# A change to a kernel

A Trainium2 kernel in Tile for eight cores. Each change is traced through the code before it is run; then its result is given, and at the end why.

## The inputs

From the reference program:

~~~python
kernel_name = 'mk_conv_seq_d2_conv_nchw512_3912d8'
~~~

The reference program's inputs, by name, type and shape, before any split over the cores:

~~~text
x: bfloat16 [8, 512, 32, 32]
L0_conv_Wq: bfloat16 [512, 512]
L0_conv_bq: bfloat16 [512]
L0_conv_Wk: bfloat16 [512, 512]
L0_conv_bk: bfloat16 [512]
L0_conv_Wv: bfloat16 [512, 512]
L0_conv_bv: bfloat16 [512]
L0_conv_Wo: bfloat16 [512, 512]
L0_conv_bo: bfloat16 [512]
L0_conv_Wsp: bfloat16 [8, 512]
L0_conv_bsp: bfloat16 [8]
L0_conv_Wse1: bfloat16 [32, 512]
L0_conv_bse1: bfloat16 [32]
L0_conv_Wse2: bfloat16 [512, 32]
L0_conv_bse2: bfloat16 [512]
L0_conv_gamma: bfloat16 [512]
L0_conv_beta: bfloat16 [512]
L1_conv_PE: bfloat16 [32, 32, 32]
L1_conv_Wq: bfloat16 [256, 512]
L1_conv_bq: bfloat16 [256]
L1_conv_Wk: bfloat16 [256, 512]
L1_conv_bk: bfloat16 [256]
L1_conv_Wv: bfloat16 [512, 512]
L1_conv_bv: bfloat16 [512]
L1_conv_W1: bfloat16 [512, 512]
L1_conv_b1: bfloat16 [512]
L1_conv_W2: bfloat16 [512, 512]
L1_conv_b2: bfloat16 [512]
~~~

## The kernel

This version passes the check below.

~~~python
import math
from contextlib import ExitStack
import ml_dtypes
import numpy as np
from concourse import bass, mybir
from concourse.libnrt import PhysicalAddress, get_dma_mask_from_physical, logical_to_physical_core_id
BF = mybir.dt.bfloat16
F32 = mybir.dt.float32
AF = mybir.ActivationFunctionType
OP = mybir.AluOpType
AX = mybir.AxisListType
NT = 8
CT = 4
H = 8
def input_shard_spec():
    return {"x": (("core_a", "core_b", "hbm"), None, None, None)}
def _pool_tables():
    n = np.arange(1024)
    r, c = n // 32, n % 32
    pm = np.zeros((1024, 49), np.float32)
    up = np.zeros((49, 1024), np.float32)
    for i in range(7):
        r0, r1 = math.floor(i * 32 / 7), math.ceil((i + 1) * 32 / 7)
        for j in range(7):
            c0, c1 = math.floor(j * 32 / 7), math.ceil((j + 1) * 32 / 7)
            pm[(r >= r0) & (r < r1) & (c >= c0) & (c < c1), i * 7 + j] = 1.0
    cell = (r * 7 // 32) * 7 + (c * 7 // 32)
    up[cell, n] = 1.0
    return pm, up
SCALE0 = 0.125
SCALE1 = 1.0 / math.sqrt(32.0)
def send_piece(tc, cc, sem, dst_ap, src_ap, first, stores):
    for arm in tc.SwitchCoreId([mybir.EngineType.Pool, mybir.EngineType.SP], n=256):
        rank = arm.logical % 8
        if rank == 0:
            if first:
                cc.wait_entry_barrier(synchronizes=dst_ap(None))
            inc = 0
            for r in range(1, 8):
                src = logical_to_physical_core_id(arm.logical + r, arm.node_id_4, trn_type="TRN2")
                inc += bin(get_dma_mask_from_physical(src, arm.pa.phys)).count("1")
            cc.wait_inc(sem, inc, acquire=dst_ap(None))
            stores()
        else:
            dst = logical_to_physical_core_id(arm.logical - rank, arm.node_id_4, trn_type="TRN2")
            pa = PhysicalAddress.from_phys(dst, node_id=arm.node_id_4)
            cc.remote_dma(dst_ap(rank), src_ap, remote_sem=sem, pid=pa.pnc, routing_id=pa.rid,
                          dma_engine_mask=get_dma_mask_from_physical(arm.pa.phys, dst))
def kernel(tc, ins, outs):
    nc = tc.nc
    out = outs[0]
    pm_np, up_np = _pool_tables()
    pm_d = nc.inline_tensor(np.ascontiguousarray(pm_np.reshape(8, 128, 49).transpose(1, 0, 2)), name="pm_tab")
    up_d = nc.inline_tensor(up_np.astype(ml_dtypes.bfloat16), name="up_tab")
    id_d = nc.inline_tensor(np.eye(128).astype(ml_dtypes.bfloat16), name="id_tab")
    hm_np = np.zeros((128, 2), np.float32)
    for i in range(2):
        hm_np[(np.arange(128) % 64) // 32 == i, i] = 1.0
    hmask_d = nc.inline_tensor(hm_np, name="hmask_tab")
    def mm(*a, **k):
        return tc.keep_in_program_order(nc.tensor.matmul(*a, **k))
    def pin(inst, on=True):
        return tc.keep_in_program_order(inst) if on else inst
    def trn(*a):
        return tc.keep_in_program_order(nc.tensor.transpose(*a))
    with ExitStack() as es:
        cp = es.enter_context(tc.sbuf_pool(name="const", bufs=1))
        ep = es.enter_context(tc.sbuf_pool(name="epool", bufs=14))
        sp = es.enter_context(tc.sbuf_pool(name="small", bufs=2))
        ps_av = es.enter_context(tc.psum_pool(name="ps_av", bufs=1))
        ps0 = ExitStack()
        ps_s = ps0.enter_context(tc.psum_pool(name="ps_s0", bufs=2))
        ps_pj = ps0.enter_context(tc.psum_pool(name="ps_pj", bufs=2))
        def slot(dt=F32):
            return ps_s.tile([128, 2, 512] if dt == F32 else [128, 4, 512], dt, tag="s", name="s")
        bsrc = ["pj"]
        flip = [0]
        def bank(dt=F32):
            shape = [128, 1, 512] if dt == F32 else [128, 2, 512]
            if bsrc[0] == "pj":
                return ps_pj.tile(shape, dt, tag="pj", name="pj")
            if bsrc[0] == "av":
                flip[0] ^= 1
                return ps_av.tile(shape, dt, tag=f"av{flip[0]}", name="pj")
            return slot(dt)
        def accs():
            return [ps_av.tile([128, 512], F32, tag=f"av{j}", name=f"av{j}") for j in range(2)]
        xs = cp.tile([128, CT, 1024], BF, name="xs", tag="tx")
        xin = ins["x"].rearrange("b (t p) h w -> p (b t) (h w)", p=128)
        for t in range(CT):
            (nc.sync if t % 2 == 0 else nc.scalar).dma_start(out=xs[:, t, :], in_=xin[:, t, :])
        wse1 = cp.tile([32, 512], BF, name="wse1")
        nc.sync.dma_start(out=wse1[:], in_=ins["L0_conv_Wse1"][:, :])
        ident = cp.tile([128, 128], BF, name="ident")
        nc.scalar.dma_start(out=ident[:], in_=id_d[:, :])
        wse2 = cp.tile([128, CT, 32], BF, name="wse2")
        nc.scalar.dma_start(out=wse2[:], in_=ins["L0_conv_Wse2"].rearrange("(t p) j -> p t j", p=128))
        wT = {}
        for nm in ["L0_conv_Wq", "L0_conv_Wk", "L0_conv_Wv", "L0_conv_Wo", "L1_conv_Wq", "L1_conv_Wk",
                   "L1_conv_Wv", "L1_conv_W1", "L1_conv_W2"]:
            ro = ins[nm].shape[0]
            w = cp.tile([128, CT, ro], BF, name="wT_" + nm, tag="tw_" + nm)
            nc.sync.dma_start_transpose(out=w[:, :, :], in_=ins[nm][:, :])
            wT[nm] = w
        col = {}
        vcols = {}
        def load_vecs(tag, vecs):
            n = sum(k for _, k in vecs)
            vrow = cp.tile([n, 128], BF, name="vrow" + tag)
            o = 0
            for name, k in vecs:
                if k == 2:
                    for c in range(2):
                        for d in range(2):
                            nc.gpsimd.dma_start(out=vrow[o:o + 2, d * 64 + c * 32:d * 64 + c * 32 + 32],
                                                in_=ins[name].rearrange("(k c d e) -> c d k e", k=2, c=2, d=2)[c, d])
                else:
                    nc.gpsimd.dma_start(out=vrow[o:o + k, :], in_=ins[name].rearrange("(k p) -> k p", p=128))
                col[name] = (tag, o)
                o += k
            return vrow
        def turn_vecs(tag, vrow):
            n = vrow.shape[0]
            p = bank(BF)
            trn(p[:, 0, 0:n], vrow[:, :], ident[0:n, 0:n])
            vcols[tag] = cp.tile([128, n], F32, name="vcol" + tag)
            nc.vector.tensor_copy(vcols[tag][:], p[:, 0, 0:n])
        def vc(name, t, k=1):
            tag, o = col[name]
            return vcols[tag][:, o + t:o + t + k]
        def vcd(name, t):
            tag, o = col[name]
            return vcols[tag][:, bass.ds(t + o, 1)]
        vrow_a = load_vecs("a", [("L0_conv_bse2", 4), ("L0_conv_bq", 4), ("L0_conv_bk", 4)])
        bse1 = cp.tile([32, 1], BF, name="bse1")
        nc.gpsimd.dma_start(out=bse1[:], in_=ins["L0_conv_bse1"].rearrange("(p f) -> p f", f=1))
        wsp = cp.tile([8, 512], BF, name="wsp")
        nc.gpsimd.dma_start(out=wsp[:], in_=ins["L0_conv_Wsp"][:, :])
        rows = cp.tile([1, 512 * 2 + 8], BF, name="rows")
        nc.gpsimd.dma_start(out=rows[:, 1024:1032], in_=ins["L0_conv_bsp"].rearrange("(o f) -> o f", o=1))
        pm = cp.tile([128, NT, 49], F32, name="pm", tag="toT")
        nc.gpsimd.dma_start(out=pm[:], in_=pm_d[:, :, :])
        up = cp.tile([49, 1024], BF, name="up")
        nc.gpsimd.dma_start(out=up[:], in_=up_d[:, :])
        vrow_b = load_vecs("b", [("L0_conv_bv", 4), ("L0_conv_gamma", 4), ("L0_conv_beta", 4), ("L1_conv_b1", 4),
                                 ("L1_conv_b2", 4), ("L1_conv_bq", 2), ("L1_conv_bk", 2)])
        for i, nm in enumerate(["L0_conv_bo", "L1_conv_bv"]):
            nc.gpsimd.dma_start(out=rows[:, 512 * i:512 * (i + 1)], in_=ins[nm].rearrange("(o f) -> o f", o=1))
        hmask = cp.tile([128, 2], F32, name="hmask")
        nc.gpsimd.dma_start(out=hmask[:], in_=hmask_d[:, :])
        k1 = cp.tile([128, 2, 1024], BF, name="k1")
        def load_pe():
            for t in range(2):
                for j in range(4):
                    nc.gpsimd.dma_start(out=k1[32 * j:32 * j + 32, t, :], in_=ins["L1_conv_PE"].rearrange("d h w -> d (h w)"))
        load_pe()
        ones = cp.tile([1, 128], BF, name="ones")
        nc.vector.memset(ones[:], 1.0)
        onesc = cp.tile([128, 1], F32, name="onesc")
        nc.vector.memset(onesc[:], 1.0)
        e8 = cp.tile([1, 128], BF, name="e8")
        nc.vector.memset(e8[:], 0.0)
        nc.vector.memset(e8[:, 8:9], 1.0)
        xpow = cp.tile([128, 1], F32, name="xpow")
        nc.vector.memset(xpow[:], -0.5)
        mrow = cp.tile([128, 1024], BF, name="mrow")
        mv = cp.tile([128, CT, 128], BF, name="mv")
        psum_x = cp.tile([128, CT], F32, name="psum_x")
        xf = cp.tile([128, CT, 1024], BF, name="xf", tag="txf")
        for t in range(CT):
            nc.vector.tensor_scalar(xf[:, t, :], xs[:, t, :], 1.0, 0.0, OP.mult, OP.add, accum_out=psum_x[:, t:t + 1])
        w_ps = slot(BF)
        for t in range(CT):
            trn(w_ps[:, 0, t * 32:(t + 1) * 32], wse1[:, t * 128:(t + 1) * 128], ident[0:32, 0:32])
        for t in range(CT):
            trn(w_ps[0:32, 2, t * 128:(t + 1) * 128], wse2[:, t, :], ident[:, :])
        wse1T = cp.tile([128, CT, 32], BF, name="wse1T")
        nc.scalar.copy(wse1T[:], w_ps[:, 0, 0:128].rearrange("p (t k) -> p t k", t=CT))
        wse2T = cp.tile([32, 512], BF, name="wse2T")
        nc.scalar.copy(wse2T[:], w_ps[0:32, 2, :])
        turn_vecs("a", vrow_a)
        w3_ps = slot(BF)
        for t in range(CT):
            trn(w3_ps[:, 0, t * 8:t * 8 + 8], wsp[:, t * 128:(t + 1) * 128], ident[0:8, 0:8])
        wspT = cp.tile([128, CT, 8], BF, name="wspT")
        nc.scalar.copy(wspT[:], w3_ps[:, 0, 0:32].rearrange("p (t k) -> p t k", t=CT))
        pooled = cp.tile([128, CT], BF, name="pooled")
        nc.vector.tensor_scalar(pooled[:], psum_x[:], 1.0 / 1024, None, OP.mult)
        h_ps = slot()
        for t in range(CT):
            mm(h_ps[0:32, 0, 0:1], wse1T[:, t, :], pooled[:, t:t + 1], start=t == 0, stop=t == CT - 1)
        h1 = cp.tile([32, 1], BF, name="h1")
        nc.vector.tensor_scalar(h1[:], h_ps[0:32, 0, 0:1], bse1[:], 0.0, OP.add, OP.max)
        for t in range(CT):
            mm(h_ps[:, 1, t:t + 1], wse2T[:, t * 128:(t + 1) * 128], h1[:], start=True, stop=True)
        cw = cp.tile([128, CT], F32, name="cw")
        nc.vector.tensor_tensor(cw[:], h_ps[:, 1, 0:CT], vc("L0_conv_bse2", 0, 4), OP.add)
        nc.scalar.activation(cw[:], cw[:], AF.Tanh, scale=0.5)
        nc.vector.tensor_scalar(cw[:], cw[:], 0.5, 0.5, OP.mult, OP.add)
        for t in (0, 3, 1, 2):
            if t == 3:
                nc.scalar.activation(xf[:, t, :], xs[:, t, :], AF.Copy, scale=cw[:, t:t + 1])
            else:
                nc.vector.tensor_scalar(xf[:, t, :], xs[:, t, :], cw[:, t:t + 1], None, OP.mult)
        sp_ps = slot()
        for n in range(NT):
            for t in range(CT):
                mm(sp_ps[:, 0, n * 8:n * 8 + 8], xs[:, t, n * 128:(n + 1) * 128], wspT[:, t, :],
                   start=(n == 0 and t == 0), stop=False, skip_group_check=True)
        for n in range(NT):
            mm(sp_ps[:, 0, n * 8:n * 8 + 8], ones[:, 0:128], rows[:, 1024:1032], start=False, stop=True, skip_group_check=True)
        th = cp.tile([128, 64], F32, name="th")
        nc.scalar.activation(th[:], sp_ps[:, 0, 0:64], AF.Tanh, scale=0.5)
        mgb = cp.tile([49, 8], BF, name="mgb")
        mtok = cp.tile([128, NT, H], F32, name="mtok")
        minv = cp.tile([128, NT, H], F32, name="minv")
        def mask_cells():
            p = bank()
            for n in range(NT):
                mm(p[0:49, 0, 0:8], pm[:, n, :], th[:, n * 8:n * 8 + 8], start=n == 0, stop=n == NT - 1)
            nc.vector.tensor_scalar(mgb[:], p[0:49, 0, 0:8], 0.0, None, OP.is_gt)
        def mask_tokens():
            p = bank()
            for n in range(NT):
                mm(p[:, 0, n * 8:n * 8 + 8], up[:, n * 128:(n + 1) * 128], mgb[:], start=True, stop=True)
            nc.vector.tensor_copy(mtok[:], p[:, 0, 0:64].rearrange("p (n h) -> p n h", n=NT))
            nc.vector.tensor_copy(v0[:, :, :, 64:65], mtok[:].unsqueeze(3))
            nc.vector.tensor_scalar(minv[:], mtok[:], -1.0, 1.0, OP.mult, OP.add)
        def mask_rows():
            nc.vector.memset(mrow[:], 1.0)
            for c in range(2):
                p = bank()
                mm(p[0:8, 0, :], mgb[:], up[:, c * 512:(c + 1) * 512], start=True, stop=True)
                nc.vector.tensor_scalar(mrow[0:8, c * 512:(c + 1) * 512], p[0:8, 0, :], -1.0, 1.0, OP.mult, OP.add)
        qk0 = cp.tile([128, 2, CT, 1024], BF, name="qk0", tag="tqk0")
        q0, k0 = qk0[:, 0], qk0[:, 1]
        v01 = cp.tile([128, NT * H * 65 + NT * 512], BF, name="v01", tag="tv01")
        v0 = v01[:, 0:NT * H * 65].rearrange("p (m h d) -> p m h d", m=NT, h=H)
        v1 = v01[:, NT * H * 65:].rearrange("p (m c) -> p m c", m=NT)
        est = cp.tile([128, 16, 2, 512], BF, name="est", tag="tbig")
        X1 = cp.tile([128, CT, 1024], BF, name="X1")
        qz = cp.tile([128, 2, 2, 1024], BF, name="qz")
        oT = cp.tile([128, CT, 1024], BF, name="oT", tag="toT")
        u9 = cp.tile([128, 512], BF, name="u9")
        bvb = cp.tile([128, 512], BF, name="bvb")
        wqk1 = {}
        dens = cp.tile([128, 128], F32, name="dens")
        denall = dens[:, 0:64].rearrange("p (a t j n) -> p a t j n", a=2, t=CT, j=2)
        tot0 = dens[:, 64:96].rearrange("p (h m j) -> p h m j", h=CT, m=4)
        sum1 = dens[:, 96:128].rearrange("p (h m j) -> p h m j", h=CT, m=4)
        sum0 = cp.tile([128, CT, 4, 2, 2], F32, name="sum0")
        def hsl(a):
            return slice(a * 512, (a + 1) * 512)
        def proj0(p, b, dst, w, bn, t, c, act=False):
            for ct in range(CT):
                mm(p[:, b, :], wT[w][:, ct, t * 128:(t + 1) * 128], xf[:, ct, hsl(c)], start=ct == 0, stop=ct == CT - 1)
            yield
            if act:
                nc.scalar.activation(dst[:, t, hsl(c)], p[:, b, :], AF.Identity, bias=vc(bn, t))
            else:
                nc.vector.tensor_scalar(dst[:, t, hsl(c)], p[:, b, :], vc(bn, t), None, OP.add)
        def q_0(p, b, t, c, act=False):
            return proj0(p, b, q0, "L0_conv_Wq", "L0_conv_bq", t, c, act)
        def k_0(p, b, t, c, act=False):
            return proj0(p, b, k0, "L0_conv_Wk", "L0_conv_bk", t, c, act)
        def v_0(p, b, m):
            for ct in range(CT):
                mm(p[:, b, :], xf[:, ct, m * 128:(m + 1) * 128], wT["L0_conv_Wv"][:, ct, :], start=ct == 0, stop=ct == CT - 1)
            yield
            mb = mtok[:, m, :].unsqueeze(2).to_broadcast([128, H, 64])
            nc.vector.tensor_tensor(v0[:, m, :, 0:64], p[:, b, :].rearrange("p (h d) -> p h d", h=H), mb, OP.mult)
            vdone.add(m)
        vdone = set()
        def mean_rows(p, b):
            xmean = cp.tile([128, CT], BF, name="xmean")
            nc.vector.tensor_tensor(xmean[:], pooled[:], cw[:], OP.mult)
            for t in range(CT):
                for ct in range(CT):
                    mm(p[:, b, t:t + 1], wT["L0_conv_Wv"][:, ct, t * 128:(t + 1) * 128], xmean[:, ct:ct + 1],
                       start=ct == 0, stop=ct == CT - 1)
            yield
            nc.vector.memset(mv[:], 0.0)
            for t in range(CT):
                for j in range(2):
                    nc.vector.tensor_copy(mv[64 * j:64 * j + 64, t, 2 * t + j:2 * t + j + 1], p[64 * j:64 * j + 64, b, t:t + 1])
                nc.vector.tensor_copy(mv[:, t, 8:9], vc("L0_conv_bv", t))
        def u_rows(p, b):
            for ct in range(CT):
                mm(p[:, b, :], mv[:, ct, :], wT["L0_conv_Wo"][:, ct, :], start=ct == 0, stop=False)
            mm(p[:, b, :], e8[:], rows[:, 0:512], start=False, stop=True)
            yield
            nc.vector.tensor_copy(u9[:], p[:, b, :])
        def bv_rows(p, b):
            mm(p[:, b, :], ones[:, 0:128], rows[:, 512:1024], start=True, stop=True)
            yield
            nc.vector.tensor_copy(bvb[:], p[:, b, :])
        def prep_l1():
            for nm in ("L1_conv_Wq", "L1_conv_Wk"):
                w = cp.tile([128, CT, 256], BF, name="wp_" + nm)
                src = wT[nm][:].rearrange("p t (k c d e) -> p t k c d e", k=2, c=2, d=2)
                dst = w[:].rearrange("p t (k d c e) -> p t k d c e", k=2, c=2, d=2)
                for t in range(CT):
                    for k in range(2):
                        for c in range(2):
                            nc.gpsimd.tensor_copy(dst[:, t, k, :, c, :], src[:, t, k, c, :, :])
                wqk1[nm] = w
            start_qk()
        def start_qk():
            for t in range(2):
                for i in range(2):
                    nc.vector.tensor_scalar(qz[:, t, i, :], k1[:, t, :], vc("L1_conv_bq", t), hmask[:, i:i + 1], OP.add, OP.mult)
                nc.vector.tensor_scalar(k1[:, t, :], k1[:, t, :], vc("L1_conv_bk", t), None, OP.add)
        at = {}
        atT = {}
        yn = {}
        def half_tiles(a):
            at[a] = cp.tile([128, 4, 512], BF, name=f"at{a}", tag="tat")
            atT[a] = cp.tile([128, CT, 512], BF, name=f"atT{a}", tag=f"tatT{a}")
            yn[a] = cp.tile([128, 4, 512], BF, name=f"yn{a}", tag="tyn")
        def s_0(u):
            a, t, m = u
            s = slot()
            ms = slice(m * 128, (m + 1) * 128)
            for j in range(2):
                mm(s[:, j, :], k0[64 * j:64 * j + 64, t, ms], q0[64 * j:64 * j + 64, t, hsl(a)], start=True, stop=True)
            e = ep.tile([128, 2, 512], BF, tag="e", name="e")
            nc.scalar.activation(e[:], s[:], AF.Exp, scale=SCALE0)
            return e
        def av_0(a, t, m, e, av):
            for n in range(4):
                for j in range(2):
                    mm(av[j][:, n * 65:n * 65 + 65], e[:, j, n * 128:(n + 1) * 128], v0[:, m, 2 * t + j, :],
                       start=(m == 0 and n == 0), stop=m == NT - 1, skip_group_check=True)
        def fin_0(a, t, av):
            den = denall[:, a, t]
            mi = minv[:, 4 * a:4 * a + 4, 2 * t:2 * t + 2].rearrange("p n h -> p h n")
            mk = mtok[:, 4 * a:4 * a + 4, 2 * t:2 * t + 2].rearrange("p n h -> p h n")
            avv = [av[j][:, 0:260].rearrange("p (n d) -> p n d", n=4) for j in range(2)]
            r = sp.tile([128, 2, 4], F32, tag="r", name="r")
            for j in range(2):
                nc.vector.tensor_tensor(den[:, j], avv[j][:, :, 64], mi[:, j], OP.add)
            nc.vector.reciprocal(r[:], den)
            nc.vector.tensor_tensor(r[:], r[:], mk, OP.mult)
            for j in range(2):
                h = 2 * t + j
                nc.vector.tensor_tensor(at[a][:, :, h * 64:(h + 1) * 64], avv[j][:, :, 0:64],
                                        r[:, j].unsqueeze(2).to_broadcast([128, 4, 64]), OP.mult)
        def tr_at(p, b, a, t):
            for n in range(4):
                trn(p[:, b, n * 128:(n + 1) * 128], at[a][:, n, t * 128:(t + 1) * 128], ident[:])
            yield
            pin(nc.vector.tensor_copy(atT[a][:, t, :], p[:, b, :]), a == 1)
        def wo_ln(p, b, a, n):
            ns = slice((4 * a + n) * 128, (4 * a + n + 1) * 128)
            y = p[:, b, :]
            mm(y, mrow[:, ns], u9[:], start=True, stop=False, skip_group_check=True)
            for ct in range(CT):
                mm(y[:, ct * 128:(ct + 1) * 128], xf[:, ct, ns], ident[:], start=False, stop=False, skip_group_check=True)
            for ct in range(CT):
                if ct == CT - 1 and a == 1:
                    yield
                mm(y, atT[a][:, ct, n * 128:(n + 1) * 128], wT["L0_conv_Wo"][:, ct, :], start=False, stop=ct == CT - 1, skip_group_check=True)
            yield
            yield from norm(y, yn[a][:, n, :], a == 1)
        def norm(y, dst, on=False):
            st = sp.tile([128, 6], F32, tag="st", name="st")
            pin(nc.vector.bn_stats(st[:], y), on)
            mvv = sp.tile([128, 2], F32, tag="mvv", name="mvv")
            pin(nc.vector.bn_aggr(mvv[:], st[:]), on)
            rs = sp.tile([128, 1], F32, tag="rs", name="rs")
            pin(nc.vector.tensor_scalar(rs[:], mvv[:, 1:2], 1e-5, None, OP.add), on)
            nc.gpsimd.tensor_tensor(rs[:], rs[:], xpow[:], OP.pow)
            yield
            pin(nc.vector.tensor_scalar(dst, y, mvv[:, 0:1], rs[:], OP.subtract, OP.mult), on)
        def tr_x1(p, b, a, ct):
            for n in range(4):
                trn(p[:, b, n * 128:(n + 1) * 128], yn[a][:, n, ct * 128:(ct + 1) * 128], ident[:])
            yield
            pin(nc.vector.tensor_scalar(X1[:, ct, hsl(a)], p[:, b, :], vc("L0_conv_gamma", ct), vc("L0_conv_beta", ct), OP.mult, OP.add), a == 1)
        def proj1(p, b, nm, t, c):
            for ct in range(CT):
                mm(p[:, b, :], wqk1[nm][:, ct, t * 128:(t + 1) * 128], X1[:, ct, hsl(c)], start=ct == 0, stop=ct == CT - 1)
        def q_1(p, b, t, c):
            proj1(p, b, "L1_conv_Wq", t, c)
            yield
            for i in range(2):
                qd = qz[:, t, i, hsl(c)]
                nc.vector.scalar_tensor_tensor(qd, p[:, b, :], hmask[:, i:i + 1], qd, OP.mult, OP.add)
        def k_1(p, b, t, c):
            proj1(p, b, "L1_conv_Wk", t, c)
            yield
            nc.vector.tensor_tensor(k1[:, t, hsl(c)], p[:, b, :], k1[:, t, hsl(c)], OP.add)
        def v_1(p, b, m):
            for ct in range(CT):
                mm(p[:, b, :], X1[:, ct, m * 128:(m + 1) * 128], wT["L1_conv_Wv"][:, ct, :], start=ct == 0, stop=ct == CT - 1)
            yield
            pin(nc.vector.tensor_tensor(v1[:, m, :], p[:, b, :], bvb[:], OP.add), m < 4)
        def s_1pair(hp, m, c, e):
            t, i = divmod(hp, 2)
            s = slot()
            ms = slice(m * 128, (m + 1) * 128)
            for j in range(2):
                mm(s[:, j, :], k1[64 * j:64 * j + 64, t, ms], qz[64 * j:64 * j + 64, t, i, hsl(c)], start=True, stop=True)
            nc.scalar.activation(e, s[:], AF.Exp, scale=SCALE1)
        def sums(hp, m, e, part):
            for j in range(2):
                jk = sp.tile([128, 512], BF, tag="jk", name="jk")
                nc.vector.tensor_scalar(jk[:], e[:, j, :], 1.0, 0.0, OP.mult, OP.add, accum_out=sum0[:, hp, m, j, part:part + 1])
        def s_1full(hp, m):
            t, i = divmod(hp, 2)
            ms = slice(m * 128, (m + 1) * 128)
            s = [slot(), slot()]
            for c in range(2):
                for j in range(2):
                    mm(s[j][:, c, :], k1[64 * j:64 * j + 64, t, ms], qz[64 * j:64 * j + 64, t, i, hsl(c)], start=True, stop=True)
            es_ = []
            for j in range(2):
                e = ep.tile([128, 2, 512], BF, tag="e", name="e")
                nc.scalar.activation(e[:], s[j][:], AF.Exp, scale=SCALE1, accum_out=sum1[:, hp, m - 4, j:j + 1])
                es_.append(e)
            return es_
        vn = {}
        def vscale0(hp):
            sm = sp.tile([128, 4, 2], F32, tag="sm", name="sm")
            nc.vector.tensor_tensor(tot0[:, hp], sum0[:, hp, :, :, 0], sum0[:, hp, :, :, 1], OP.add)
            nc.vector.reciprocal(sm[:], tot0[:, hp])
            w = cp.tile([128, 8, 2, 64], BF, tag="tw_L1_conv_W" + "qk"[hp % 2], name="vn")
            nc.vector.tensor_tensor(w[:, 0:4], v1[:, 0:4, hp * 128:(hp + 1) * 128].rearrange("p m (h d) -> p m h d", h=2),
                                    sm[:].unsqueeze(3).to_broadcast([128, 4, 2, 64]), OP.mult)
            vn[hp] = w
        def vscale1(hp, m):
            sm = sp.tile([128, 2], F32, tag="sm1", name="sm1")
            nc.vector.reciprocal(sm[:], sum1[:, hp, m - 4, :])
            nc.vector.tensor_tensor(vn[hp][:, m], v1[:, m, hp * 128:(hp + 1) * 128].rearrange("p (h d) -> p h d", h=2),
                                    sm[:].unsqueeze(2).to_broadcast([128, 2, 64]), OP.mult)
        def av_1(hp, m, ea, eb, av):
            for c in range(2):
                for j, e in enumerate((ea[c], eb[c])):
                    mm(av[c][64 * j:64 * j + 64, :], vn[hp][:, m, j, :], e, start=m == 0, stop=m == NT - 1)
        def fin_1(hp, c, av, act):
            (nc.scalar.copy if act else nc.vector.tensor_copy)(oT[:, hp, hsl(c)], av[c][:])
        def chunk(*work, dt=F32):
            if bsrc[0] != "s" and (dt == F32 or len(work) > 2):
                per = 1 if dt == F32 else 2
                for i in range(0, len(work), per):
                    p = bank(dt)
                    parts = [f(p, b, *args) for b, (f, *args) in enumerate(work[i:i + per])]
                    for g in parts:
                        next(g)
                    for g in parts:
                        for _ in g:
                            pass
                return
            p = bank(dt)
            parts = [f(p, b, *args) for b, (f, *args) in enumerate(work)]
            for g in parts:
                next(g)
            for g in parts:
                for _ in g:
                    pass
        half_tiles(0)
        L0U = [(a, t, m) for a in range(2) for t in range(CT) for m in range(NT)]
        held = {}
        def begin(key, *w, dt=F32):
            def run():
                p = bank(dt)
                held[key] = [f(p, b, *args) for b, (f, *args) in enumerate(w)]
                for g in held[key]:
                    next(g)
            return run
        def step(*keys):
            def run():
                for k in keys:
                    for g in held[k]:
                        next(g, None)
            return run
        def src(to):
            return lambda: bsrc.__setitem__(0, to)
        def work(*w, dt=F32):
            return lambda: chunk(*w, dt=dt)
        bg = {
            0: [work((v_0, 0), (v_0, 1))],
            1: [work((k_0, 1, 0), (k_0, 1, 1))],
            2: [work((q_0, 1, 0), (v_0, 2))],
            3: [work((v_0, 3), (v_0, 4))],
            4: [work((v_0, 5),)],
            5: [work((v_0, 6), (k_0, 2, 0))],
            6: [work((v_0, 7), (k_0, 2, 1))],
            7: [work((q_0, 2, 0),)],
            8: [work((k_0, 3, 0),), lambda: turn_vecs("b", vrow_b)],
            9: [work((k_0, 3, 1),), prep_l1],
            10: [work((q_0, 3, 0),)],
            12: [mask_rows, work((tr_at, 0, 0), (tr_at, 0, 1), dt=BF)],
            13: [work((q_0, 0, 1),)],
            14: [work((mean_rows,),), work((bv_rows,),)],
            15: [work((u_rows,),)],
            16: [lambda: half_tiles(1), work((q_0, 1, 1),)],
            17: [work((tr_at, 0, 2), (tr_at, 0, 3), dt=BF)],
            18: [work((wo_ln, 0, 0),)],
            19: [work((wo_ln, 0, 1),)],
            20: [work((wo_ln, 0, 2),)],
            21: [work((wo_ln, 0, 3),)],
            22: [work((q_0, 2, 1),)],
            23: [work(*[(tr_x1, 0, ct) for ct in range(CT)], dt=BF)],
            24: [work((k_1, 0, 0),)],
            25: [work((q_1, 0, 0),)],
            26: [work((q_0, 3, 1),)],
            27: [work((k_1, 1, 0),)],
            28: [work((q_1, 1, 0),)],
            29: [work((tr_at, 1, 0), (tr_at, 1, 1), dt=BF), work((v_1, 0),)],
            30: [work((tr_at, 1, 2), dt=BF), work((v_1, 1),)],
            31: [work((v_1, 2),)],
            40: [work((k_1, 0, 1),), work((v_1, 4),)],
            41: [work((v_1, 3),), work((v_1, 5),)],
            42: [work((v_1, 6),), work((v_1, 7),)],
            43: [work((q_1, 1, 1),)],
            45: [work((k_1, 1, 1),)],
        }
        def pump(i):
            for f in bg.pop(i, ()):
                f()
        pend = []
        cur = {}
        def do_av0(limit, keep):
            n = 0
            while pend and n < limit and len(pend) > keep and pend[0][2] in vdone:
                a, t, m, e = pend.pop(0)
                if m == 0:
                    if n:
                        pump(ses)
                    cur["av"] = accs()
                av_0(a, t, m, e, cur["av"])
                if m == NT - 1:
                    fin_0(a, t, cur["av"])
                n += 1
        ses = 0
        chunk((q_0, 0, 0), (k_0, 0, 0, True))
        for s_i in range(32):
            for u in L0U[2 * s_i:2 * s_i + 2]:
                pend.append((*u, s_0(u)))
            if s_i == 0:
                mask_cells()
                chunk((k_0, 0, 1, True),)
                mask_tokens()
            do_av0(3, 2)
            pump(ses)
            ses += 1
        ps0.close()
        ps_s = es.enter_context(tc.psum_pool(name="ps_s1", bufs=3))
        bsrc[0] = "s"
        todo = [divmod(k, 4) for k in range(16)]
        def fill(n):
            for hp, m in todo[:n]:
                s_1pair(hp, m, 0, est[:, hp * 4 + m])
            del todo[:n]
        fill(2)
        do_av0(2, 0)
        p = bank()
        held[0] = [wo_ln(p, b, 1, b) for b in range(2)]
        for g in held[0]:
            fill(1)
            next(g)
        bsrc[0] = "av"
        fill(1)
        chunk((tr_at, 1, 3), dt=BF)
        begin(2, (wo_ln, 1, 2))()
        fill(1)
        step(0, 0, 0)()
        fill(1)
        begin(3, (wo_ln, 1, 3))()
        step(2, 3, 2, 3, 2, 3)()
        fill(6)
        chunk(*[(tr_x1, 1, ct) for ct in range(CT)], dt=BF)
        fill(2)
        chunk((q_1, 0, 1))
        fill(1)
        for m in range(4):
            sums(0, m, est[:, m], 0)
        ses = 40
        assert not todo
        assert not pend
        eb = {}
        def av_step(hp, m):
            a0, a1 = (est[:, hp * 4 + m], eb[hp, m]) if m < 4 else eb[hp, m]
            if m < 4:
                av_1(hp, m, (a0[:, 0, :], a1[:, 0, :]), (a0[:, 1, :], a1[:, 1, :]), cur["av"])
            else:
                av_1(hp, m, (a0[:, 0, :], a0[:, 1, :]), (a1[:, 0, :], a1[:, 1, :]), cur["av"])
        for hp in range(CT):
            for s_i in range(2):
                for m in (2 * s_i, 2 * s_i + 1):
                    e = ep.tile([128, 2, 512], BF, tag="e", name="e")
                    s_1pair(hp, m, 1, e[:])
                    eb[hp, m] = e
                    sums(hp, m, e, 1)
                if hp:
                    av_step(hp - 1, 4 + s_i)
                pump(ses)
                ses += 1
            vscale0(hp)
            for m in range(4, 8):
                eb[hp, m] = s_1full(hp, m)
                vscale1(hp, m)
                if hp and m < 6:
                    av_step(hp - 1, m + 2)
                if m == 5:
                    pump(ses)
                    bsrc[0] = "s"
                    if hp:
                        for c in range(2):
                            fin_1(hp - 1, c, cur["av"], False)
                    cur["av"] = accs()
                if hp < CT - 1:
                    sums(hp + 1, m - 4, est[:, hp * 4 + m], 0)
                for mm_ in ({6: (0, 1, 2), 7: (3, 4, 5)} if hp == CT - 1 else {6: (0, 1), 7: (2, 3)}).get(m, ()):
                    av_step(hp, mm_)
                pump(ses)
                ses += 1
        mj = sp.tile([1, 1], F32, tag="mj", name="mj")
        tc.keep_in_program_order(nc.scalar.activation(mj[:], xpow[0:1, :], AF.Mish))
        w1p = slot()
        def w1_q0(cts):
            for ct in cts:
                for oc in range(CT):
                    mm(w1p[:, oc // 2, (oc % 2) * 256:(oc % 2) * 256 + 256], wT["L1_conv_W1"][:, ct, oc * 128:(oc + 1) * 128],
                       oT[:, ct, 0:256], start=ct == 0 and oc % 2 == 0, stop=ct == CT - 1, skip_group_check=True)
        ea, ebb = eb[CT - 1, 6]
        av_1(CT - 1, 6, (ea[:, 0, :], ea[:, 1, :]), (ebb[:, 0, :], ebb[:, 1, :]), cur["av"])
        w1_q0((0,))
        ea, ebb = eb[CT - 1, 7]
        av_1(CT - 1, 7, (ea[:, 0, :], ea[:, 1, :]), (ebb[:, 0, :], ebb[:, 1, :]), cur["av"])
        assert not bg, bg
        for qt, f in enumerate((nc.vector.tensor_copy, nc.vector.tensor_copy, nc.scalar.copy, nc.scalar.copy)):
            f(oT[:, CT - 1, qt * 256:(qt + 1) * 256], cur["av"][qt // 2][:, (qt % 2) * 256:(qt % 2) * 256 + 256])
        w1_q0((1, 2))
        tc.keep_in_program_order(nc.tensor.addr_align(256, 0, 0))
        w1_q0((CT - 1,))
        good = cp.tile([128, 128], F32, name="good")
        cnt = cp.tile([128, 1], F32, name="cnt")
        nc.vector.tensor_scalar(good[:], dens[:], 1e-25, None, OP.is_ge)
        nc.vector.scalar_tensor_tensor(good[:], dens[:], 1e25, good[:], OP.is_le, OP.mult, accum_out=cnt[:])
        fp = slot()
        mm(fp[0:1, 0, 0:1], cnt[:], onesc[:], start=True, stop=True)
        flag = cp.tile([1, 1], mybir.dt.int32, name="flag")
        nc.vector.tensor_scalar(flag[:], fp[0:1, 0, 0:1], 16383.5, None, OP.is_lt)
        def safe_all():
            ssb = cp.tile([128, 1024], F32, name="ssb", tag="tw_L0_conv_Wq")
            e2 = cp.tile([128, 2, 1024], BF, name="e2", tag="tw_L0_conv_Wk")
            e, eT = e2[:, 0, :], e2[:, 1, :]
            fa, fb, fc, fd = (x[:].rearrange("p a n -> p (a n)") for x in (at[1], yn[1], atT[0], atT[1]))
            kst, xst, hst = fa[:, 0:1024], fa[:, 1024:1536], fa[:, 1536:2048]
            bm = [fb[:, 0:1024], fb[:, 1024:2048]]
            vst = fc[:, 0:1040].rearrange("p (m j d) -> p m j d", m=NT, j=2)
            qst, ob, mst, kmb = (fc[:, 1040 + 128 * k:1168 + 128 * k] for k in range(4))
            ynb, xb, qs2 = fd[:, 0:512], fd[:, 512:1024], fd[:, 1024:2048]
            wst = fb[:, 0:512]
            def flat(ap):
                return ap.rearrange("p a n -> p (a n)")
            def four(ap):
                return ap.rearrange("p (a n) -> p a n", a=CT)
            load_pe()
            start_qk()
            with tc.For_i(0, CT) as t:
                nc.scalar.copy(kst, k0[:, bass.ds(t, 1), :].rearrange("p a n -> p (a n)"))
                nc.vector.tensor_copy(vst, v0[:, :, bass.ds(2 * t, 2), :])
                for j in range(2):
                    nc.vector.tensor_scalar(ob, ident[:, bass.ds(2 * t + j, 1)].to_broadcast([128, 128]), -8e9, None, OP.mult)
                    p = slot()
                    for c in range(2):
                        mm(p[:, c, :], ob, mrow[:, hsl(c)], start=True, stop=True)
                    nc.vector.tensor_copy(bm[j], flat(p[:]))
                with tc.For_i(0, NT) as n:
                    nc.scalar.copy(qst, flat(q0[:, bass.ds(t, 1), bass.ds(n * 128, 128)]))
                    for j in range(2):
                        rw = slice(64 * j, 64 * j + 64)
                        s = slot()
                        for c in range(2):
                            mm(s[:, c, :], qst[rw], kst[rw, hsl(c)], start=True, stop=True)
                        nc.vector.tensor_tensor(ssb[:], flat(s[:]), bm[j], OP.add)
                        mx = sp.tile([128, 1], F32, tag="mx", name="mx")
                        nc.vector.tensor_reduce(mx[:], ssb[:], AX.X, OP.max)
                        nc.vector.tensor_scalar(mx[:], mx[:], -SCALE0, None, OP.mult)
                        nc.scalar.activation(e, ssb[:], AF.Exp, bias=mx[:], scale=SCALE0)
                        pt = slot(BF)
                        for mb in range(NT):
                            trn(pt[:, mb // 4, (mb % 4) * 128:(mb % 4) * 128 + 128], e[:, mb * 128:(mb + 1) * 128], ident[:])
                        nc.vector.tensor_copy(eT, flat(pt[:, 0:2, :]))
                        o = accs()[0]
                        for mb in range(NT):
                            mm(o[:, 0:65], eT[:, mb * 128:(mb + 1) * 128], vst[:, mb, j, :], start=mb == 0, stop=mb == NT - 1)
                        r = sp.tile([128, 1], F32, tag="rr", name="rr")
                        nc.vector.tensor_tensor(r[:], o[:, 64:65], flat(minv[:, bass.ds(n, 1), bass.ds(2 * t + j, 1)]), OP.add)
                        nc.vector.reciprocal(r[:], r[:])
                        nc.vector.tensor_tensor(r[:], r[:], flat(mtok[:, bass.ds(n, 1), bass.ds(2 * t + j, 1)]), OP.mult)
                        nc.vector.tensor_scalar(ob[:, 64 * j:64 * j + 64], o[:, 0:64], r[:], None, OP.mult)
                    pt = slot(BF)
                    trn(pt[:, 0, 0:128], ob, ident[:])
                    nc.vector.tensor_copy(hm[:, bass.ds(t, 1), bass.ds(n * 128, 128)], pt[:, 0:1, 0:128])
            with tc.For_i(0, NT) as n:
                ns = bass.ds(n * 128, 128)
                nc.scalar.copy(four(xst), xf[:, :, ns])
                nc.scalar.copy(four(hst), hm[:, :, ns])
                nc.scalar.copy(mst, mrow[:, ns])
                y = slot()[:, 0, :]
                mm(y, mst, u9[:], start=True, stop=False, skip_group_check=True)
                for ct in range(CT):
                    mm(y[:, ct * 128:(ct + 1) * 128], xst[:, ct * 128:(ct + 1) * 128], ident[:], start=False, stop=False, skip_group_check=True)
                for ct in range(CT):
                    mm(y, hst[:, ct * 128:(ct + 1) * 128], wT["L0_conv_Wo"][:, ct, :], start=False, stop=ct == CT - 1, skip_group_check=True)
                for _ in norm(y, ynb):
                    pass
                pt = slot(BF)
                for ct in range(CT):
                    trn(pt[:, 0, ct * 128:(ct + 1) * 128], ynb[:, ct * 128:(ct + 1) * 128], ident[:])
                for ct in range(CT):
                    nc.vector.tensor_scalar(xb[:, ct * 128:(ct + 1) * 128], pt[:, 0, ct * 128:(ct + 1) * 128],
                                            vc("L0_conv_gamma", ct), vc("L0_conv_beta", ct), OP.mult, OP.add)
                nc.scalar.copy(X1[:, :, ns], four(xb))
                p = slot()
                for w, nm in enumerate(("L1_conv_Wq", "L1_conv_Wk")):
                    for t in range(2):
                        for ct in range(CT):
                            mm(p[:, 0, (2 * w + t) * 128:(2 * w + t) * 128 + 128], wqk1[nm][:, ct, t * 128:(t + 1) * 128],
                               xb[:, ct * 128:(ct + 1) * 128], start=w + t + ct == 0, stop=ct == CT - 1, skip_group_check=True)
                for ct in range(CT):
                    mm(p[:, 1, :], xb[:, ct * 128:(ct + 1) * 128], wT["L1_conv_Wv"][:, ct, :], start=ct == 0, stop=ct == CT - 1)
                pq, pk = (p[:, 0, 256 * w:256 * w + 256].rearrange("p (t n) -> p t n", t=2) for w in range(2))
                for i in range(2):
                    qd = qz[:, :, i, ns]
                    nc.vector.scalar_tensor_tensor(qd, pq, hmask[:, i:i + 1], qd, OP.mult, OP.add)
                nc.vector.tensor_tensor(k1[:, :, ns], pk, k1[:, :, ns], OP.add)
                nc.vector.tensor_tensor(v1[:, bass.ds(n, 1), :], p[:, 1:2, :], bvb[:].unsqueeze(1), OP.add)
            qv = qz[:].rearrange("p t i n -> p (t i) n")
            with tc.For_i(0, 2) as t:
                nc.scalar.copy(kst, flat(k1[:, bass.ds(t, 1), :]))
                with tc.For_i(0, 2) as i:
                    nc.scalar.copy(qs2, flat(qv[:, bass.ds(2 * t + i, 1), :]))
                    nc.vector.memset(ssb[:], 0.0)
                    with tc.For_i(0, NT) as m:
                        nc.scalar.copy(kmb, kst[:, bass.ds(m * 128, 128)])
                        for j in range(2):
                            s = slot()
                            for c in range(2):
                                mm(s[:, c, :], kmb[64 * j:64 * j + 64], qs2[64 * j:64 * j + 64, hsl(c)], start=True, stop=True)
                            mx = sp.tile([128, 1], F32, tag="mx", name="mx")
                            nc.vector.tensor_reduce(mx[:], flat(s[:]), AX.X, OP.max)
                            nc.vector.tensor_scalar(mx[:], mx[:], -SCALE1, None, OP.mult)
                            sm = sp.tile([128, 1], F32, tag="rr", name="rr")
                            nc.scalar.activation(e2[:, j, :], flat(s[:]), AF.Exp, bias=mx[:], scale=SCALE1, accum_out=sm[:])
                            nc.vector.reciprocal(sm[:], sm[:])
                            nc.vector.tensor_scalar(ob[:, 64 * j:64 * j + 64], flat(v1[:, bass.ds(m, 1), bass.ds((4 * t + 2 * i + j) * 64, 64)]),
                                                    sm[:], None, OP.mult)
                        o = slot()
                        for j in range(2):
                            for c in range(2):
                                mm(o[64 * j:64 * j + 64, c, :], ob[:, 64 * j:64 * j + 64], e2[:, j, hsl(c)], start=True, stop=True)
                        nc.vector.tensor_tensor(ssb[:], ssb[:], flat(o[:]), OP.add)
                    nc.vector.tensor_copy(flat(oT[:, bass.ds(2 * t + i, 1), :]), ssb[:])
            for w, src in (("L1_conv_W1", oT), ("L1_conv_W2", hm)):
                with tc.For_i(0, CT) as oc:
                    nc.vector.tensor_copy(four(wst), wT[w][:, :, bass.ds(oc * 128, 128)])
                    p = slot()
                    for ct in range(CT):
                        mm(p[:, 0, :], wst[:, ct * 128:(ct + 1) * 128], src[:, ct, 0:512], start=ct == 0, stop=ct == CT - 1)
                    if src is oT:
                        nc.scalar.activation(flat(hm[:, bass.ds(oc, 1), 0:512]), p[:, 0, :], AF.Mish, bias=vcd("L1_conv_b1", oc))
                    else:
                        nc.vector.scalar_tensor_tensor(flat(fin[0][:, bass.ds(oc, 1), :]), p[:, 0, 0:256], vcd("L1_conv_b2", oc),
                                                       flat(X1[:, bass.ds(oc, 1), 0:256]), OP.add, OP.add)
        hm = cp.tile([128, CT, 1024], BF, name="hm", tag="tx")
        fin01 = cp.tile([128, 2, CT, 256], BF, name="fin01", tag="tw_L0_conv_Wv")
        fin = [fin01[:, 0], fin01[:, 1]]
        big = cp.tile([128, 2, 7, CT, 256], BF, name="recv01", tag="tbig")
        rt = [[ep.tile([128, CT, 256], BF, tag="e", name="recv") for _ in range(7)] for _ in range(2)]
        recv = [[big[:, q, r] for r in range(7)] for q in range(2)] + [[x[:] for x in q] for q in rt]
        def quarter(w, src, qt, ocs, evac):
            p = slot()
            qs = slice(qt * 256, (qt + 1) * 256)
            for ct in range(CT):
                for i, oc in enumerate(ocs):
                    mm(p[:, i // 2, (i % 2) * 256:(i % 2) * 256 + 256], wT[w][:, ct, oc * 128:(oc + 1) * 128], src[:, ct, qs],
                       start=ct == 0 and i % 2 == 0, stop=ct == CT - 1, skip_group_check=True)
            for i, oc in enumerate(ocs):
                evac(oc, qs, p[:, i // 2, (i % 2) * 256:(i % 2) * 256 + 256])
        def w1(qt):
            quarter("L1_conv_W1", oT, qt, range(CT), lambda oc, qs, po: nc.scalar.activation(
                hm[:, oc, qs], po, AF.Mish, bias=vc("L1_conv_b1", oc)))
        def w2(qt, ocs=range(CT)):
            quarter("L1_conv_W2", hm, qt, ocs, lambda oc, qs, po: nc.vector.scalar_tensor_tensor(
                fin[qt][:, oc, :], po, vc("L1_conv_b2", oc), X1[:, oc, qs], OP.add, OP.add))
        with tc.collective(replica_groups=[list(range(8))], shared_outs=[big[:]] + [x[:] for q in rt for x in q], sems=6) as cc:
            npiece = [0]
            def send(qt, ocs=range(CT)):
                qs = slice(qt * 256, (qt + 1) * 256)
                os_ = slice(ocs[0], ocs[-1] + 1)
                def stores():
                    for r in range(8):
                        nc.sync.dma_start(
                            out=out[r].rearrange("(t p) h w -> p t (h w)", p=128)[:, os_, qs],
                            in_=fin[qt][:, os_] if r == 0 else recv[qt][r - 1][:, os_])
                def dst(rank):
                    if rank is None:
                        return [big[:, qt, :, os_]] if qt < 2 else [x[:, os_] for x in recv[qt]]
                    return recv[qt][rank - 1][:, os_].rearrange("p t n -> p (t n)")
                send_piece(tc, cc, cc.sems[npiece[0]], dst, fin[qt][:, os_].rearrange("p t n -> p (t n)"), npiece[0] == 0, stores)
                npiece[0] += 1
            for oc in range(CT):
                nc.scalar.activation(hm[:, oc, 0:256], w1p[:, oc // 2, (oc % 2) * 256:(oc % 2) * 256 + 256],
                                     AF.Mish, bias=vc("L1_conv_b1", oc))
            w2(0, (0, 1))
            w1(1)
            w2(0, (2, 3))
            bad = nc.values_load(flag[0:1, 0:1], min_val=0, max_val=1,
                                 skip_runtime_bounds_check_because="the flag is a comparison result, 0 or 1")
            with tc.If(bad > 0, preferred_fallthrough_block=False):
                safe_all()
            fin23 = cp.tile([128, 2, CT, 256], BF, name="fin23", tag="tat")
            fin += [fin23[:, 0], fin23[:, 1]]
            send(0, (0, 1))
            send(0, (2, 3))
            w2(1, (0, 1))
            w2(1, (2, 3))
            send(1)
            w1(2)
            w1(3)
            w2(2, (0, 1))
            w2(2, (2, 3))
            send(2)
            w2(3, (0, 1))
            send(3, (0, 1))
            w2(3, (2, 3))
            send(3, (2, 3))
~~~

## The check

Each version is built for the chip and then run in the instruction-level simulator with its race detector on. The run must end, and the outputs must be finite and agree with the reference within bounds. A version can fail by a data race, a semaphore race, a deadlock, NaN or inf, wrong values, a read of memory that it has not written, or a refusal by the build. The simulator fills memory that was never written with NaN and refuses most reads of bytes that still belong to an earlier tile. Tile gives a tile its slot at its first write; tiles of one tag take their slots in the order in which the code first writes them, while other ready work may be reordered; a deadlock over slots is found when the kernel is built.

## Change 1, to the kernel above

~~~diff
--- before.py
+++ after.py
@@ -630,11 +630,6 @@
         ea, ebb = eb[CT - 1, 7]
         av_1(CT - 1, 7, (ea[:, 0, :], ea[:, 1, :]), (ebb[:, 0, :], ebb[:, 1, :]), cur["av"])
         assert not bg, bg
-        for qt, f in enumerate((nc.vector.tensor_copy, nc.vector.tensor_copy, nc.scalar.copy, nc.scalar.copy)):
-            f(oT[:, CT - 1, qt * 256:(qt + 1) * 256], cur["av"][qt // 2][:, (qt % 2) * 256:(qt % 2) * 256 + 256])
-        w1_q0((1, 2))
-        tc.keep_in_program_order(nc.tensor.addr_align(256, 0, 0))
-        w1_q0((CT - 1,))
         good = cp.tile([128, 128], F32, name="good")
         cnt = cp.tile([128, 1], F32, name="cnt")
         nc.vector.tensor_scalar(good[:], dens[:], 1e-25, None, OP.is_ge)
@@ -642,7 +637,16 @@
         fp = slot()
         mm(fp[0:1, 0, 0:1], cnt[:], onesc[:], start=True, stop=True)
         flag = cp.tile([1, 1], mybir.dt.int32, name="flag")
-        nc.vector.tensor_scalar(flag[:], fp[0:1, 0, 0:1], 16383.5, None, OP.is_lt)
+        def evac_last(qt, f):
+            pin(f(oT[:, CT - 1, qt * 256:(qt + 1) * 256], cur["av"][qt // 2][:, (qt % 2) * 256:(qt % 2) * 256 + 256]))
+        evac_last(0, nc.vector.tensor_copy)
+        evac_last(2, nc.scalar.copy)
+        pin(nc.vector.tensor_scalar(flag[:], fp[0:1, 0, 0:1], 16383.5, None, OP.is_lt))
+        evac_last(1, nc.vector.tensor_copy)
+        evac_last(3, nc.scalar.copy)
+        w1_q0((1, 2))
+        tc.keep_in_program_order(nc.tensor.addr_align(256, 0, 0))
+        w1_q0((CT - 1,))
         def safe_all():
             ssb = cp.tile([128, 1024], F32, name="ssb", tag="tw_L0_conv_Wq")
             e2 = cp.tile([128, 2, 1024], BF, name="e2", tag="tw_L0_conv_Wk")
@@ -756,17 +760,8 @@
                                 mm(o[64 * j:64 * j + 64, c, :], ob[:, 64 * j:64 * j + 64], e2[:, j, hsl(c)], start=True, stop=True)
                         nc.vector.tensor_tensor(ssb[:], ssb[:], flat(o[:]), OP.add)
                     nc.vector.tensor_copy(flat(oT[:, bass.ds(2 * t + i, 1), :]), ssb[:])
-            for w, src in (("L1_conv_W1", oT), ("L1_conv_W2", hm)):
-                with tc.For_i(0, CT) as oc:
-                    nc.vector.tensor_copy(four(wst), wT[w][:, :, bass.ds(oc * 128, 128)])
-                    p = slot()
-                    for ct in range(CT):
-                        mm(p[:, 0, :], wst[:, ct * 128:(ct + 1) * 128], src[:, ct, 0:512], start=ct == 0, stop=ct == CT - 1)
-                    if src is oT:
-                        nc.scalar.activation(flat(hm[:, bass.ds(oc, 1), 0:512]), p[:, 0, :], AF.Mish, bias=vcd("L1_conv_b1", oc))
-                    else:
-                        nc.vector.scalar_tensor_tensor(flat(fin[0][:, bass.ds(oc, 1), :]), p[:, 0, 0:256], vcd("L1_conv_b2", oc),
-                                                       flat(X1[:, bass.ds(oc, 1), 0:256]), OP.add, OP.add)
+            w1_q0(range(CT))
+            tc.keep_in_program_order(nc.scalar.activation(mj[:], xpow[0:1, :], AF.Mish))
         hm = cp.tile([128, CT, 1024], BF, name="hm", tag="tx")
         fin01 = cp.tile([128, 2, CT, 256], BF, name="fin01", tag="tw_L0_conv_Wv")
         fin = [fin01[:, 0], fin01[:, 1]]
@@ -788,7 +783,7 @@
         def w2(qt, ocs=range(CT)):
             quarter("L1_conv_W2", hm, qt, ocs, lambda oc, qs, po: nc.vector.scalar_tensor_tensor(
                 fin[qt][:, oc, :], po, vc("L1_conv_b2", oc), X1[:, oc, qs], OP.add, OP.add))
-        with tc.collective(replica_groups=[list(range(8))], shared_outs=[big[:]] + [x[:] for q in rt for x in q], sems=6) as cc:
+        with tc.collective(replica_groups=[list(range(8))], shared_outs=[big[:]] + [x[:] for q in rt for x in q], sems=7) as cc:
             npiece = [0]
             def send(qt, ocs=range(CT)):
                 qs = slice(qt * 256, (qt + 1) * 256)
@@ -804,23 +799,24 @@
                     return recv[qt][rank - 1][:, os_].rearrange("p t n -> p (t n)")
                 send_piece(tc, cc, cc.sems[npiece[0]], dst, fin[qt][:, os_].rearrange("p t n -> p (t n)"), npiece[0] == 0, stores)
                 npiece[0] += 1
-            for oc in range(CT):
-                nc.scalar.activation(hm[:, oc, 0:256], w1p[:, oc // 2, (oc % 2) * 256:(oc % 2) * 256 + 256],
-                                     AF.Mish, bias=vc("L1_conv_b1", oc))
-            w2(0, (0, 1))
-            w1(1)
-            w2(0, (2, 3))
             bad = nc.values_load(flag[0:1, 0:1], min_val=0, max_val=1,
                                  skip_runtime_bounds_check_because="the flag is a comparison result, 0 or 1")
             with tc.If(bad > 0, preferred_fallthrough_block=False):
                 safe_all()
             fin23 = cp.tile([128, 2, CT, 256], BF, name="fin23", tag="tat")
             fin += [fin23[:, 0], fin23[:, 1]]
+            for oc in range(CT):
+                nc.scalar.activation(hm[:, oc, 0:256], w1p[:, oc // 2, (oc % 2) * 256:(oc % 2) * 256 + 256],
+                                     AF.Mish, bias=vc("L1_conv_b1", oc))
+            w2(0, (0, 1))
             send(0, (0, 1))
+            w1(1)
+            w2(0, (2, 3))
             send(0, (2, 3))
             w2(1, (0, 1))
+            send(1, (0, 1))
             w2(1, (2, 3))
-            send(1)
+            send(1, (2, 3))
             w1(2)
             w1(3)
             w2(2, (0, 1))
~~~

### Trace

1. Hunks in order.
 - Hunk 1 removes the four `oT` evacuations, `w1_q0((1, 2))`, the `addr_align` and `w1_q0((CT - 1,))` from before the `good`/`cnt` block.
 - Hunk 2 puts them back after the `fp` matmul as `evac_last` calls, pinned, in the order 0, 2, flag, 1, 3. It touches the PSUM tiles `av0`/`av1`, `fp`, `w1p`, and `oT[:, 3]`.
 - Hunk 3 drops the W1/W2 loops that ended `safe_all` and adds `w1_q0(range(CT))` and a second `Mish` into `mj`.
 - Hunk 4 raises `sems` from 6 to 7.
 - Hunk 5 moves the `If` ahead of the quarter-0 Mish, `w2(0)` and `w1(1)`, interleaves the sends, and splits `send(1)` in two.

2. Evacuations. `evac_last` writes `oT[:, 3, qt*256:(qt+1)*256]` from `cur["av"][qt // 2]`. Trips: qt 0 reads av0 columns 0:256 on Vector, qt 2 reads av1 columns 0:256 on Scalar, qt 1 reads av0 256:512 on Vector, qt 3 reads av1 256:512 on Scalar. All 1024 columns are covered once. Could Vector and Scalar meet in a bank? Vector stays in av0 and Scalar in av1, two separate tiles of one 2 KiB bank each, and the Trainium skill's PSUM page limits collisions to one bank and quadrant. The last writers of both are the matmuls of `av_1(CT - 1, 7, ...)`, ahead of the copies by true dependency.

3. Does pinning the flag between two Vector evacuations close a circle? The flag reads `fp`, written by `mm(fp[0:1, 0, 0:1], cnt[:], onesc[:])`. That matmul is pinned on TensorE after `av_1(3, 7)` and before `w1_q0((1, 2))`. It needs `cnt`, from two unpinned Vector instructions that need `dens` only. `dens` is filled by `fin_0`, `vscale0` and the Exp `accum_out` writes; none depends on an evacuation. The chain is dens, cnt, fp, flag, evac 1, and nothing points back. `w1_q0((CT - 1,))` needs only evac 0, since it reads `oT[:, 3, 0:256]`.

4. Slots at this point. `ps_s1` has 3 slots of 2 banks and `ps_av` has 2 banks: 8 in all. `s_1full(3, 7)` takes two slots, released after their Exps; `w1p` holds one from `w1_q0((0,))`. `fp` takes a slot once an older Exp is done, and those Exps precede `av_1(3, 7)` already. No wait depends on `w1p` being released.

5. Accumulation in `w1p`. ct 0 runs with `start=True` at oc 0 (bank 0) and oc 2 (bank 1); oc 1 and 3 run with start off on columns 256:512, whose bits that start just cleared, so they overwrite. ct 1 to 3 add. The `fp` matmul in between, with its own start, lies in a different slot, so its bank-wide clearing does not reach `w1p`. The rerun in `safe_all` begins again with ct 0 and clears both banks before writing; the stale sum vanishes.

6. `w1p` is now live across the `If`, read afterwards by `nc.scalar.activation(hm[:, oc, 0:256], w1p[...])`. Does `safe_all` still fit in two slots? `fp` is freed by the flag.
 - First region: `p` is freed by the copy to `bm[j]`; then `s`, `pt`, `o` (in `ps_av`), next `s`. Each third tile waits only for a finished reader.
 - Second region: `y`, `pt`, `p`. `p` needs `y` freed; `y`'s last reader is the final instruction of `norm`, which `pt` already waits for through `ynb`.
 - Third region: `s` for j 0, `s` for j 1, `o`. `o` needs the first `s` freed by its Exp, which it needs anyway for `e2`.
Two slots suffice and no cycle appears. `accs()[0]` reuses av0 after the evacuations, which are all ahead of the branch.

7. What the removed loops supplied: `hm[:, :, 0:512]` and `fin[0]` from the safe results. After the change these are produced after the branch in both cases. Quarter 0 comes from `w1p`, which the branch recomputes from the new `oT`; quarter 1 comes from `w1(1)`, reading `oT` after the branch. `w2(0)` and `w2(1)` read `X1` after the branch too. `fin[0]` is thus written once, by `w2(0)`. `wst`, `vcd` are left unused, which harms nothing.

8. `hm` (tag `tx`, one slot, formerly `xs`) now has its first write in program order inside the `If`, at `nc.vector.tensor_copy(hm[:, bass.ds(t, 1), ...], pt...)`. If the branch is not taken, who writes the bytes? The four Mish activations write `hm[:, 0:4, 0:256]` before `w2(0, (0, 1))` reads exactly that range; `w1(1)`, `w1(2)`, `w1(3)` write the other quarters before their `w2`. No read meets an unwritten byte. Are the old readers of `xs` finished? They are the `accum_out` pass, the `xf` scaling and the `sp_ps` matmuls. The matmuls feed `th`, `mgb`, `mtok`, then `v0`; the `xf` passes feed the projections. All of them are upstream of `w1p`, which the first Mish waits for. How the builder accounts for a slot claimed inside a branch is not printed; the data flow orders the accesses on both paths.

9. `fin01` (tag `tw_L0_conv_Wv`) is first written by `w2(0)` after the branch. `wT["L0_conv_Wv"]` is last read by `v_0` and `mean_rows`, and `safe_all` does not read it. `fin23` shares `tat` with `at[1]`, which `safe_all` uses as `fa`; it is still created after the branch.

10. The second `Mish` writes `mj`, a [1,1] tile of `sp`, from `xpow[0:1, :]`. `w1_q0` and `mj` are defined before `safe_all` runs. The operands are the same as in the first use. It restores the activation set after the safe Exps.

11. Collective. Pieces: 0(0,1), 0(2,3), 1(0,1), 1(2,3), 2, 3(0,1), 3(2,3): seven, indices 0 to 6, matching `sems=7`. Each piece has its own semaphore, so the increments of one cannot fill another's wait. For `send(1, (0, 1))` the destination is `big[:, 1, r, 0:2]`, for the second `2:4`; the rank 0 wait acquires `big[:, 1, :, os_]` over the same halves, and the stores use `os_` on both sides. Halves are disjoint and together cover the four channel tiles.

12. Send timing. `send(0, (0, 1))` still comes first and carries the entry barrier. `est`, whose slot `big` takes, is last read by `av_step(3, 3)`, before the flag. Rank 0's Sync wait can block Sync and Pool, but the `w1(1)` and `w2` that follow use TensorE, Scalar and Vector. `fin[0][:, 0:2]` is written by `w2(0, (0, 1))` just before the send, and `w2(0, (2, 3))` writes the other half. Every core issues pieces in the same order, so no core waits for a piece that a peer withholds.

13. Weighing: no fault was found. The riskiest new access is the Mish read of `w1p` after a branch that may rewrite it; the `start=ct == 0 and oc % 2 == 0` of the rerun and the two free slots close it. Second is `hm` claimed within the branch, closed by the Mish writes ahead of every `hm` read after the branch. The forecast is that the version passes, with the remaining doubt on the builder's handling of that claim.

Verdict before the run: it passes the check (chance of passing: 77 in 100).

### Result

The version deadlocked.

~~~text
concourse.bass_interp.DeadlockException: Deadlock detected!
Tile s_2539 (needed by I-2524, BassTileLoopBlock from kernel.py::667) is waiting for a slot of tag 's' (without tag= or offset=, a tile's tag is its name) of pool 'ps_s1' (bufs=3); only 1 of that tag's slots is held (by s_2442), but this control-flow block can't start until as many are free as its body uses.
If the tiles on a line above must be live at the same time, raise bufs= for their tag or give some of them another tag.
Core 0 deadlocked waiting for tile slot s_2539 (space=PSUM, bytes=524288, tag=Some("s_ps_s1_1626")) in instruction I-2524
Core 0, ins I-2630, BassTileLoopBlock from kernel.py::703 deadlocked waiting for instruction I-2629, InstTensorCopy from kernel.py::702 to complete in instruction I-2630
Core 0, ins I-2630, BassTileLoopBlock from kernel.py::703 deadlocked waiting for instruction I-2552, BassTileBranchHintPlaceholder from kernel.py::676 to start in instruction I-2630
Core 0, ins I-2630, BassTileLoopBlock from kernel.py::703 deadlocked waiting for instruction I-2549, BassTileBranchHintPlaceholder from kernel.py::676 to start in instruction I-2630
Core 0, ins I-2630, BassTileLoopBlock from kernel.py::703 deadlocked waiting for instruction I-2527, BassTileBranchHintPlaceholder from kernel.py::667 to start in instruction I-2630
Core 0, ins I-2630, BassTileLoopBlock from kernel.py::703 deadlocked waiting for instruction I-2628, InstMatmult from kernel.py::65 to start in instruction I-2630
Core 0, ins I-2630, BassTileLoopBlock from kernel.py::703 deadlocked waiting for instruction I-2529, BassTileBranchHintPlaceholder from kernel.py::667 to start in instruction I-2630
Core 0, ins I-2630, BassTileLoopBlock from kernel.py::703 deadlocked waiting for instruction I-2545, In
~~~

## Trying a fix

The message says that the loop block at line 667, by line count `with tc.For_i(0, CT) as t:` in `safe_all`, needs `s_2539`, and that `s_2442` holds one of the 3 slots of tag `s`. The block must find as many slots free as its body uses. That body makes far more than three `s` tiles, so likely three are asked for and two are free. Step 6 counted only tiles live together. `s_2442` is likely `w1p`: hunk 5 moved its Mish readers behind the `If`, so it cannot be released before the loops. The list is cut. This repair releases `w1p` before the branch. All 8 PSUM banks are taken, so its readers go ahead of the `If`, and the branch recomputes quarter 0 with `w1(0)` in a fresh slot. This also covers the later loops.

~~~diff
--- before.py
+++ after.py
@@ -761,6 +761,5 @@
                         nc.vector.tensor_tensor(ssb[:], ssb[:], flat(o[:]), OP.add)
                     nc.vector.tensor_copy(flat(oT[:, bass.ds(2 * t + i, 1), :]), ssb[:])
-            w1_q0(range(CT))
-            tc.keep_in_program_order(nc.scalar.activation(mj[:], xpow[0:1, :], AF.Mish))
+            w1(0)
         hm = cp.tile([128, CT, 1024], BF, name="hm", tag="tx")
         fin01 = cp.tile([128, 2, CT, 256], BF, name="fin01", tag="tw_L0_conv_Wv")
@@ -800,4 +799,7 @@
                 send_piece(tc, cc, cc.sems[npiece[0]], dst, fin[qt][:, os_].rearrange("p t n -> p (t n)"), npiece[0] == 0, stores)
                 npiece[0] += 1
+            for oc in range(CT):
+                nc.scalar.activation(hm[:, oc, 0:256], w1p[:, oc // 2, (oc % 2) * 256:(oc % 2) * 256 + 256],
+                                     AF.Mish, bias=vc("L1_conv_b1", oc))
             bad = nc.values_load(flag[0:1, 0:1], min_val=0, max_val=1,
                                  skip_runtime_bounds_check_because="the flag is a comparison result, 0 or 1")
@@ -806,7 +808,4 @@
             fin23 = cp.tile([128, 2, CT, 256], BF, name="fin23", tag="tat")
             fin += [fin23[:, 0], fin23[:, 1]]
-            for oc in range(CT):
-                nc.scalar.activation(hm[:, oc, 0:256], w1p[:, oc // 2, (oc % 2) * 256:(oc % 2) * 256 + 256],
-                                     AF.Mish, bias=vc("L1_conv_b1", oc))
             w2(0, (0, 1))
             send(0, (0, 1))
~~~

With the four Mish reads before the `If`, `w1p` and `fp` are both finished and all three `s` slots can be free when the loops start. `hm` is again first written before the branch. On the safe path `w1(0)` overwrites quarter 0 of `hm` from the new `oT`, after the last read of the head outputs, and its Mish also replaces the one into `mj`. What remains is a fault hidden by the deadlock, perhaps in the seven pieces or the pinned order; that is the smaller weight. Chance of passing: 85 in 100.

The patched version passed the check.

The run confirms that ending `w1p`'s life before the `If` frees the slots; it was not run on a chip. That cures the fault. Given up are the late place of the quarter 0 Mish reads from hunk 5, the reuse of `w1p` in `safe_all`, and the second Mish into `mj`. The result does not show whether the branch was taken, so `w1(0)` there rests on the code.

## Why change 1 failed

The rule that decides here is in the message: this control-flow block, the loop at line 667, can't start until as many slots of tag `s` are free as its body uses, even where the body would use them one after another. One of three slots was held, two were free, and the block still waited, so its body counts three.

In the first kernel the same loops and three slots stood, but the Mish reads came before the `If` and `safe_all` never touched `w1p`.

On a chip. The build stops while the instructions are being ordered, so no program exists and nothing reaches a chip.

The trace in hindsight. Step 6 went wrong. It saw that "`w1p` is now live across the `If`" and asked the right question, then answered it by walking the tiles one at a time: "Two slots suffice and no cycle appears." The printed code showed the parts to count: `bufs=3`, a loop body that writes `p`, `s` and `pt` from `slot()`, and a `w1p` whose last readers had moved behind the `If`.

Step 4's "No wait depends on `w1p` being released" holds for the tiles ahead of the branch that it counts, but not for the loops inside it. Step 13 named this very access as the riskiest and closed it with "the two free slots", the number that was one short.

Step 12's "Rank 0's Sync wait can block Sync and Pool" says too much, though the deadlock does not turn on it: `cc.wait_inc` as written only declares the count and holds no engine, and it is the stores, issued on Sync and reading the acquired buffers, that wait for it.

Step 8's doubt about a slot claimed inside a branch was put on `hm`, which the printed part of the message does not name. The patched version does not settle that doubt, since there `hm` is first written before the branch. The same question, asked of tag `s` in step 6, was the one that decided.

To carry over. When a change keeps a pool tile live across an `If` or a loop, count the slots that a block inside uses as claimed together at its start, and check that this many are free beside the live tile. The count is of slots, not of `slot()` calls: the first loop body makes more than three `s` tiles and still starts with three slots free, as the passing versions show. Sequential reuse did not bring that count down to two here.
